# Separate statistics slots for the last group of graphs in the second layer norm's tail

A Trainium2 kernel in raw Bass, reviewed for correctness before it was run.

## The reference

~~~python
import numpy as np
import jax
import jax.numpy as jnp
def _softmax(x, axis=-1):
    return jax.nn.softmax(x, axis=axis)
def _gelu(x):
    return jax.nn.gelu(x, approximate=True)
def _silu(x):
    return jax.nn.silu(x)
def _sigmoid(x):
    return jax.nn.sigmoid(x)
def _layernorm(x, axis=-1, eps=1e-05):
    m = jnp.mean(x, axis=axis, keepdims=True)
    v = jnp.var(x, axis=axis, keepdims=True)
    return (x - m) / jnp.sqrt(v + eps)
def _scatter_add(tgt, idx, src, axis=0):
    return tgt.at[idx].add(src)
def _segment_sum(src, seg, n):
    return jax.ops.segment_sum(src, seg, n)
kernel_name = 'mk_adj_resnorm_d1_adj_r2_861b0e'
def setup_inputs(seed: int=0):
    np.random.seed(seed)
    _w = jnp.asarray
    def _rec_inputs():
        import jax
        import jax.numpy as jnp
        _gk = jax.random.key(seed)
        x = 7.22e-05 + 1 * jax.random.normal(jax.random.fold_in(_gk, 1), (64, 128, 256), jnp.float32)
        _a = jax.random.bernoulli(jax.random.fold_in(_gk, 2), 0.0625, (64, 128, 128))
        _a = jnp.logical_or(_a, jnp.swapaxes(_a, -1, -2))
        _a = jnp.logical_or(_a, jnp.eye(128, dtype=bool))
        _af = _a.astype(jnp.float32)
        _af = _af * jax.random.uniform(jax.random.fold_in(_gk, 3), (64, 128, 128), jnp.float32, 0.05, 1)
        adj = _af
        return (x, adj)
    x, adj = _rec_inputs()
    def _L0_gnn_setup():
        import jax, jax.numpy as jnp
        import numpy as np
        EPS_LN = 1e-05
        def hypergraph_conv(x, adj, W, b):
            N, C, _ = adj.shape
            H = (adj != 0).astype(x.dtype)
            w = adj.reshape(N, -1)[:, :C]
            xw = jnp.einsum('ncd,hd->nch', x, W)
            Dn = jnp.einsum('nce,ne->nc', H, w)
            Dn = jnp.where(Dn > 0, 1.0 / Dn, 0.0)
            Be = H.sum(axis=1)
            Be = jnp.where(Be > 0, 1.0 / Be, 0.0)
            m = Be[:, :, None] * jnp.einsum('nce,nch->neh', H, xw)
            out = Dn[:, :, None] * jnp.einsum('nce,neh->nch', H, m)
            return out + b
        def layer_norm(x, g, b):
            mu = jnp.mean(x, axis=-1, keepdims=True)
            var = jnp.var(x, axis=-1, keepdims=True)
            return (x - mu) * jax.lax.rsqrt(var + EPS_LN) * g + b
        key = jax.random.key(seed)
        ks = jax.random.split(key, 4)
        N, C, Din, Dh, Dout = (16, 512, 256, 512, 256)
        x = jax.random.normal(ks[0], (N, C, Din), dtype=jnp.float32)
        adj = jax.random.uniform(ks[1], (N, C, C), dtype=jnp.float32, minval=0.1, maxval=1.0)
        W1 = jax.random.normal(ks[2], (Dh, Din), dtype=jnp.float32) * (1.0 / np.sqrt(Din))
        b1 = jnp.zeros((Dh,), dtype=jnp.float32)
        gamma = jnp.ones((Dh,), dtype=jnp.float32)
        beta = jnp.zeros((Dh,), dtype=jnp.float32)
        W2 = jax.random.normal(ks[3], (Dout, Dh), dtype=jnp.float32) * (1.0 / np.sqrt(Dh))
        b2 = jnp.zeros((Dout,), dtype=jnp.float32)
        return {'x': x, 'adj': adj, 'W1': W1, 'b1': b1, 'gamma': gamma, 'beta': beta, 'W2': W2, 'b2': b2}
    _L0_gnn_all = _L0_gnn_setup()
    _L0_gnn_in = {k: v for k, v in _L0_gnn_all.items() if k in ('W1', 'b1', 'gamma', 'beta', 'W2', 'b2')}
    del _L0_gnn_all
    return {'x': x, 'adj': adj, 'L0_gnn_W1': _L0_gnn_in['W1'], 'L0_gnn_b1': _L0_gnn_in['b1'], 'L0_gnn_gamma': _L0_gnn_in['gamma'], 'L0_gnn_beta': _L0_gnn_in['beta'], 'L0_gnn_W2': _L0_gnn_in['W2'], 'L0_gnn_b2': _L0_gnn_in['b2']}
def reference(x, adj, L0_gnn_W1, L0_gnn_b1, L0_gnn_gamma, L0_gnn_beta, L0_gnn_W2, L0_gnn_b2):
    import jax
    import jax.numpy as jnp
    def _L0_gnn_ref(x, adj, W1, b1, gamma, beta, W2, b2):
        import jax, jax.numpy as jnp
        import numpy as np
        EPS_LN = 1e-05
        def hypergraph_conv(x, adj, W, b):
            N, C, _ = adj.shape
            H = (adj != 0).astype(x.dtype)
            w = adj.reshape(N, -1)[:, :C]
            xw = jnp.einsum('ncd,hd->nch', x, W)
            Dn = jnp.einsum('nce,ne->nc', H, w)
            Dn = jnp.where(Dn > 0, 1.0 / Dn, 0.0)
            Be = H.sum(axis=1)
            Be = jnp.where(Be > 0, 1.0 / Be, 0.0)
            m = Be[:, :, None] * jnp.einsum('nce,nch->neh', H, xw)
            out = Dn[:, :, None] * jnp.einsum('nce,neh->nch', H, m)
            return out + b
        def layer_norm(x, g, b):
            mu = jnp.mean(x, axis=-1, keepdims=True)
            var = jnp.var(x, axis=-1, keepdims=True)
            return (x - mu) * jax.lax.rsqrt(var + EPS_LN) * g + b
        h = jax.nn.relu(hypergraph_conv(x, adj, W1, b1))
        h = layer_norm(h, gamma, beta)
        y = hypergraph_conv(h, adj, W2, b2)
        return y + x
    x = _layernorm(x + _L0_gnn_ref(x, adj, L0_gnn_W1, L0_gnn_b1, L0_gnn_gamma, L0_gnn_beta, L0_gnn_W2, L0_gnn_b2), axis=-1)
    return x
_drawn_inputs = setup_inputs
def setup_inputs(seed=0):
    import zlib
    import numpy as np
    out = dict(_drawn_inputs(seed))
    spreads = {'L0_gnn_b1': (0.0, 0.1),
     'L0_gnn_gamma': (1.0, 0.2),
     'L0_gnn_beta': (0.0, 0.1),
     'L0_gnn_b2': (0.0, 0.342)}
    factors = {}
    for name, (base, spread) in spreads.items():
        noise = np.random.default_rng([zlib.crc32(name.encode()), seed]).standard_normal(out[name].shape)
        drawn = base * np.exp(spread * noise) if base else spread * noise
        out[name] = jnp.asarray(drawn.astype(out[name].dtype))
    for name, factor in factors.items():
        out[name] = (out[name] * factor).astype(out[name].dtype)
    return out
~~~

## The kernel before

This version passed the check below.

Parts that the change does not touch are left out, as marked.

~~~python
from contextlib import ExitStack
import concourse.bass as bass
from concourse import mybir
ALU = mybir.AluOpType
ACT = mybir.ActivationFunctionType
AX = mybir.AxisListType
F32 = mybir.dt.float32
F32R = mybir.dt.float32r
BF16 = mybir.dt.bfloat16
P = 128
PER = 4
BANK = 512
EPS = 1e-5
WARM_UP = 26
TINY = 1.1754944e-38
def hypergraph_block(nc, x, adj, W1, b1, gamma, beta, W2, b2, out):
    N, C, DIN = x.shape
    HID = W1.shape[0]
    DOUT = W2.shape[0]
    KD, KH = DIN // P, HID // P
    GROUPS = N // PER
    assert C == P and DIN == DOUT == 2 * P and HID == BANK and GROUPS % 2 == 0
# ... lines 23 to 26 left out
    with ExitStack() as ctx:
        def sb(name, shape, dt=F32):
            return ctx.enter_context(nc.sbuf_tensor(name, shape, dt))
        def sem(name):
            return ctx.enter_context(nc.semaphore(name))
# ... lines 32 to 34 left out
        ident_2 = sb("ident_2", [P, P])
        half_power = sb("half_power", [P, PER])
        w1_raw = sb("w1_raw", [P, KH, DIN])
        w2_raw = sb("w2_raw", [P, KD, HID])
# ... lines 39 to 49 left out
        b2_half = sb("b2_half", [P, DOUT])
        adj_sb = sb("adj_sb", [P, 2, PER, P])
        w_sb = sb("w_sb", [P, 2, PER, P])
        x_sb = sb("x_sb", [P, 2, PER, DIN])
        xb_sb = sb("xb_sb", [P, 2, PER, DIN])
        h_sb = sb("h_sb", [P, PER, P], BF16)
        hw_sb = sb("hw_sb", [P, PER, P])
        degree = sb("degree", [P, 4, PER])
        drow_sb = sb("drow_sb", [P, 2, PER, P])
        diag_sb = sb("diag_sb", [P, PER, P])
        ht_sb = sb("ht_sb", [P, PER, P])
        members = sb("members", [P, PER])
        binv = sb("binv", [P, 2, PER])
        htb_sb = sb("htb_sb", [P, PER, P])
        at_sb = sb("at_sb", [P, PER, P])
        at_hi = sb("at_hi", [P, 2, PER, P], F32R)
        at_lo = sb("at_lo", [P, 2, PER, P], F32R)
        u_hi = sb("u_hi", [P, KD, PER * P], F32R)
        u_lo = sb("u_lo", [P, KD, PER * P], F32R)
        r_sb = sb("r_sb", [P, KH, PER * P])
        r_hi = sb("r_hi", [P, KH, PER * P], F32R)
        r_lo = sb("r_lo", [P, KH, PER * P], F32R)
        sq_sb = sb("sq_sb", [P, KH, PER * P])
        pair_sb = sb("pair_sb", [P, 2, PER * P])
        q_sb = sb("q_sb", [P, PER * P])
        scratch = sb("scratch", [P, PER, P])
        sum_sq = sb("sum_sq", [P, PER])
        stat1 = sb("stat1", [P, 4, PER])
        rstd1 = sb("rstd1", [P, PER])
        g_sb = sb("g_sb", [P, PER, DOUT])
        g_hi = sb("g_hi", [P, PER, DOUT], F32R)
        g_lo = sb("g_lo", [P, PER, DOUT], F32R)
        z_sb = sb("z_sb", [P, 2, PER, DOUT])
        bn_sb = sb("bn_sb", [P, PER, 6])
        mv_sb = sb("mv_sb", [P, PER, 2])
        var2 = sb("var2", [P, PER])
        mean2 = sb("mean2", [P, PER])
        rstd2 = sb("rstd2", [P, PER])
        shift2 = sb("shift2", [P, PER])
        bank_h = ctx.enter_context(nc.psum_tensor("bank_h", [P, BANK], F32))
        bank_q = ctx.enter_context(nc.psum_tensor("bank_q", [P, BANK], F32))
        bank_v = ctx.enter_context(nc.psum_tensor("bank_v", [P, 2, BANK], F32))
        bank_g = ctx.enter_context(nc.psum_tensor("bank_g", [P, PER, BANK], F32))
        bank_h_bf = bank_h[:, :].bitcast(BF16)
        last_z = [bank[:, 0:DOUT] for bank in (bank_v[:, 0], bank_v[:, 1], bank_h, bank_q)]
        SUM = DOUT
        weights_in = [sem(f"weights_in{n}") for n in range(4)]
        adj_in = [sem("adj_in_even"), sem("adj_in_odd")]
        x_in = [sem("x_in_even"), sem("x_in_odd")]
        stored = [sem("stored_even"), sem("stored_odd")]
        consts_zeroed = sem("consts_zeroed")
        consts_ready = sem("consts_ready")
        vec_turned, vec_ready = sem("vec_turned"), sem("vec_ready")
        w1_turned, w1_hi_ready, w1_ready = sem("w1_turned"), sem("w1_hi_ready"), sem("w1_ready")
        w2_turned, w2_t_ready, w2_scaled = sem("w2_turned"), sem("w2_t_ready"), sem("w2_scaled")
        w2_added = sem("w2_added")
        w2_summed, w2_centred, w2_hi_ready = sem("w2_summed"), sem("w2_centred"), sem("w2_hi_ready")
        w2_ready, beta_ready, c2_made = sem("w2_ready"), sem("beta_ready"), sem("c2_made")
        c2_ready = sem("c2_ready")
        degree_summed, hw_ready = sem("degree_summed"), sem("hw_ready")
        degree_step, d_ready = sem("degree_step"), sem("d_ready")
        diag_ready, diag_summed, drow0_ready = sem("diag_ready"), sem("diag_summed"), sem("drow0_ready")
        rows_stored = sem("rows_stored")
        drow_in = [sem("drow_in_even"), sem("drow_in_odd")]
        h_turned = sem("h_turned")
        ht_ready, b_step, b_ready, htb_ready = sem("ht_ready"), sem("b_step"), sem("b_ready"), sem("htb_ready")
        h_ready, at_made, at_ready = sem("h_ready"), sem("at_made"), sem("at_ready")
        at_hi_ready, at_lo_ready = sem("at_hi_ready"), sem("at_lo_ready")
        g_hi_ready, g_lo_ready = sem("g_hi_ready"), sem("g_lo_ready")
        u_made, u_hi_ready, u_lo_ready = sem("u_made"), sem("u_hi_ready"), sem("u_lo_ready")
        v_made, relu_ready, sq_ready = sem("v_made"), sem("relu_ready"), sem("sq_ready")
        r_hi_ready, r_lo_ready = sem("r_hi_ready"), sem("r_lo_ready")
# ... lines 122 to 128 left out
        vector_passed = sem("vector_passed")
        var2_ready, rstd2_ready, shift2_ready = sem("var2_ready"), sem("rstd2_ready"), sem("shift2_ready")
        out_ready = sem("out_ready")
        def graph(n):
            return slice(n * P, (n + 1) * P)
        def graphs(half):
            return slice(0, PER) if half is None else slice(half * (PER // 2), (half + 1) * (PER // 2))
        def each(half):
            return range(PER)[graphs(half)]
# ... lines 138 to 147 left out
        d_rows = nc.dram_tensor("d_rows", [GROUPS, PER, P], F32, kind="Internal").ap()
        block = ctx.enter_context(nc.Block())
        @block.sync
        def _(sp):
# ... lines 152 to 163 left out
            def turn_d(j, odd, load=True):
# ... lines 165 to 171 left out
                sp.dma_start(drow_sb[:, odd], d_rows[bass.ds(j, 1)].to_broadcast([P, PER, P])).then_inc(drow_in[odd], 16)
            def store(i, odd, half=None):
                part, n = graphs(half), len(each(half))
                sp.wait_ge(out_ready, i + (half or 0) + 1)
                sp.dma_start(out_dram[:, bass.ds(i * PER + part.start, n)],
                             z_sb[:, odd, part]).then_inc(stored[odd], 16)
            load_adj(0, 0)
            sp.dma_start(w1_raw[:, :, :], W1.rearrange("(k p) d -> p k d", p=P)).then_inc(weights_in[1], 16)
# ... lines 180 to 207 left out
        def _(pe):
# ... lines 209 to 230 left out
            def make_v(i, k):
                if k < 2:
                    pe.wait_ge(u_lo_ready, i * KD + (k + 1))
                else:
                    pe.wait_ge(relu_ready, i * KH + (k - 1))
                terms = [(w, u, c) for c in range(KD) for w, u in ((w1_hi, u_hi), (w1_lo, u_hi), (w1_hi, u_lo))]
# ... lines 237 to 244 left out
            def start_g(i, n, chunks=range(KH)):
                for k in chunks:
                    pe.matmul(bank_g[:, n, 0:W2COLS], r_hi[:, k, graph(n)], w2_hi[:, k], start=(k == 0), stop=False)
                    pe.matmul(bank_g[:, n, 0:DOUT], r_hi[:, k, graph(n)], w2_lo[:, k], start=False, stop=False,
                              skip_group_check=True)
            def finish_g(i, n, last=False):
                if n == 0:
                    pe.wait_ge(r_lo_ready, (i + 1) * KH)
                for k in range(KH):
                    mm = pe.matmul(bank_g[:, n, 0:W2COLS], r_lo[:, k, graph(n)], w2_hi[:, k], start=False,
                                   stop=(k == KH - 1))
                if n == PER - 1 or (last and n == PER // 2 - 1):
                    mm.then_inc(g_made, 1)
            def turn_q(i):
                pe.wait_ge(q_ready, i + 1)
                if isinstance(i, int) and i == 0:
                    pe.wait_ge(drow0_ready, 1)
                else:
                    pe.wait_ge(q_summed, i)
                for n in range(PER):
# ... lines 265 to 307 left out
            def step(i, odd, first=False, ahead=2):
                if ahead:
                    turn_h(i + 1)
                for k in range(KH):
# ... lines 312 to 314 left out
                    if first and k == 1:
                        sum_w2()
                    if ahead and k == (KH - 1 if first else 2):
                        make_at(i + 1)
                if first:
# ... lines 320 to 322 left out
                    start_g(i, 0, range(KH // 2))
                else:
                    make_y(i - 1, 1 - odd, 0, lambda: pe.wait_ge(relu_ready, i * KH + 3))
                    pe.wait_ge(r_hi_ready, i * KH + 2)
# ... lines 327 to 333 left out
                if ahead:
                    if first:
                        make_u(i + 1, 1 - odd, lambda c: pe.wait_ge(relu_ready, KH - 1 + c))
                    else:
                        make_u(i + 1, 1 - odd, lambda c: pe.wait_ge(z_ready, i * 2 - 1 + c))
                if first:
                    pe.wait_ge(c2_ready, 1)
                    start_g(i, 1)
                finish_g(i, 1, last=not ahead)
                start_g(i, 2, range(KH // 2))
                if not ahead:
# ... lines 345 to 354 left out
            for n in range(PER):
                if n < 2:
                    pe.wait_ge(z_ready, (GROUPS - 1) * 2 - 1 + n)
                elif n == 3:
                    pe.wait_ge(q_summed, GROUPS)
                pe.matmul(last_z[n], ident_2[:, :], xb_sb[:, 1, n], start=True, stop=False)
            for half in range(2):
                pe.wait_ge(g_ready, (GROUPS - 1) * 2 + half + 1)
                for n in each(half):
                    mm = pe.matmul(last_z[n], at_sb[:, n], g_sb[:, n], start=False, stop=True)
                mm.then_inc(y_made, 1)
        @block.scalar
        def _(act):
            def sum_degree(j):
                act.wait_ge(hw_ready, j)
                act.wait_ge(d_ready, j)
                for n in range(PER):
                    ins = nc.scalar.activation(hw_sb[:, n], hw_sb[:, n], ACT.Copy,
                                               accum_out=degree[:, 0, n:n + 1])
                ins.then_inc(degree_summed, 1)
            def read_ht(j):
                act.wait_ge(h_turned, j + 1)
                act.wait_ge(at_made, j)
                act.wait_ge(b_ready, j)
                for n in range(PER):
                    ins = nc.scalar.activation(ht_sb[:, n], bank_h_bf[:, graph(n)], ACT.Copy,
                                               accum_out=members[:, n:n + 1])
                ins.then_inc(ht_ready, 1)
            def make_htb(j):
                act.wait_ge(b_ready, j + 1)
                act.wait_ge(at_made, j)
                for n in range(PER):
                    ins = nc.scalar.activation(htb_sb[:, n], ht_sb[:, n], ACT.Copy, scale=binv[:, 1, n:n + 1])
                ins.then_inc(htb_ready, 1)
            def read_at_hi(j, odd):
                act.wait_ge(at_ready, j + 1)
                if not isinstance(j, int) or j >= 2:
                    act.wait_ge(y_made, (j - 1) * 2)
                nc.scalar.activation(at_hi[:, odd].rearrange("p n c -> p (n c)"),
                                     at_sb[:, :, :].rearrange("p n c -> p (n c)"), ACT.Copy).then_inc(at_hi_ready, 1)
            def split_u(j):
                for c in range(KD):
                    act.wait_ge(u_made, j * KD + (c + 1))
                    nc.scalar.activation(u_hi[:, c], bank_v[:, c], ACT.Copy).then_inc(u_hi_ready, 1)
            def relu(i, k, first):
                act.wait_ge(v_made, i * KH + (k + 1))
                if not first:
                    act.wait_ge(r_lo_ready, i * KH + (k + 1 - KH))
                nc.scalar.activation(r_sb[:, k], bank_v[:, k % 2], ACT.Relu,
                                     bias=vec[:, k:k + 1]).then_inc(relu_ready, 1)
            def square(i, k, first):
                act.wait_ge(relu_ready, i * KH + (k + 1))
                if not first:
                    act.wait_ge(pairs_ready, i * 2 - k // 2)
                nc.scalar.activation(sq_sb[:, k], r_sb[:, k], ACT.Square).then_inc(sq_ready, 1)
            def normalise(i, odd):
                act.wait_ge(shift2_ready, i + 1)
                for n in range(PER):
                    ins = nc.scalar.activation(z_sb[:, odd, n], z_sb[:, odd, n], ACT.Identity,
                                               bias=shift2[:, n:n + 1], scale=rstd2[:, n:n + 1])
                ins.then_inc(out_ready, 1)
            def sum_q(i):
                act.wait_ge(q_turned, i + 1)
                if not isinstance(i, int) or i >= 1:
                    act.wait_ge(var1_ready, i)
                for n in range(PER):
                    ins = nc.scalar.activation(scratch[:, n], bank_q[:, graph(n)], ACT.Copy,
                                               accum_out=sum_sq[:, n:n + 1])
                ins.then_inc(q_summed, 1)
            row = adj[0:PER, 0, :].unsqueeze(0).to_broadcast([P, PER, P])
            act.dma_start(w_sb[:, 0], row).then_inc(adj_in[0], 16)
            for n, v in enumerate((b1, gamma, beta)):
                act.dma_start(vec_rows[n * KH:(n + 1) * KH, :],
                              v.rearrange("(k p) -> k p", p=P)).then_inc(weights_in[0], 16)
            read_ht(0)
            make_htb(0)
            act.wait_ge(diag_summed, 1)
            nc.scalar.activation(drow_sb[:, 0].rearrange("p n c -> p (n c)"), bank_q[:, :],
                                 ACT.Copy).then_inc(drow0_ready, 1)
            act.wait_ge(w1_turned, 1)
            nc.scalar.activation(w1_hi[:, :, :], bank_g[:, 0:KD], ACT.Copy).then_inc(w1_hi_ready, 1)
            act.wait_ge(vec_turned, 1)
            nc.scalar.activation(vec[:, :], bank_v[:, 0, 0:3 * KH], ACT.Copy).then_inc(vec_ready, 1)
            read_at_hi(0, 0)
            split_u(0)
            sum_degree(1)
            act.wait_ge(vec_ready, 1)
            def step(i, odd, first=False, ahead=2):
                if ahead and not first:
                    read_ht(i + 1)
                relu(i, 0, first)
                if first:
                    read_ht(1)
                elif ahead:
                    make_htb(i + 1)
                else:
                    square(i, 0, first)
                relu(i, 1, first)
# ... lines 453 to 484 left out
        def _(dve):
            def make_h(j, odd):
                dve.wait_ge(adj_in[odd], arrival(j, odd, 2))
                dve.wait_ge(h_turned, j)
                dve.wait_ge(degree_summed, j)
                nc.vector.tensor_scalar(h_sb[:, :, :], adj_sb[:, odd], 0.0, None,
                                        ALU.not_equal).then_inc(h_ready, 1)
            def guard_d(j):
                dve.wait_ge(degree_summed, j + 1)
                nc.vector.tensor_scalar(degree[:, 1], degree[:, 0], TINY, None, ALU.max).then_inc(degree_step, 1)
            def invert_d(j):
                dve.wait_ge(degree_step, j * 2 + 1)
                nc.vector.reciprocal(degree[:, 2], degree[:, 1]).then_inc(degree_step, 1)
            def select_d(j):
# ... lines 499 to 503 left out
                nc.vector.scalar_tensor_tensor(out=degree[:, 3], in0=degree[:, 0], scalar=0.0, in1=degree[:, 2],
                                               op0=ALU.is_gt, op1=ALU.mult).then_inc(d_ready, 1)
            def make_d(j):
                guard_d(j)
                invert_d(j)
                select_d(j)
            def make_b(j):
                dve.wait_ge(ht_ready, j + 1)
                nc.vector.tensor_scalar(binv[:, 0], members[:, :], 1.0, None, ALU.max).then_inc(b_step, 1)
                dve.wait_ge(b_step, j + 1)
                dve.wait_ge(htb_ready, j)
                nc.vector.reciprocal(binv[:, 1], binv[:, 0]).then_inc(b_ready, 1)
            def make_at_sb(j, odd):
                dve.wait_ge(at_made, j + 1)
                if isinstance(j, int) and j == 0:
                    dve.wait_ge(drow0_ready, 1)
                else:
                    dve.wait_ge(drow_in[odd], (j + odd) * 8)
                    dve.wait_ge(at_lo_ready, j)
                nc.vector.tensor_tensor(at_sb[:, :, :].rearrange("p n c -> p (n c)"), bank_h[:, :],
                                        drow_sb[:, odd].rearrange("p n c -> p (n c)"), ALU.mult).then_inc(at_ready, 1)
            def split_u(j, chunks=range(KD)):
                for c in chunks:
                    dve.wait_ge(u_hi_ready, j * KD + (c + 1))
                    nc.vector.tensor_tensor(u_lo[:, c], bank_v[:, c], u_hi[:, c].bitcast(F32),
                                            ALU.subtract).then_inc(u_lo_ready, 1)
            def make_var1(i, half=None):
                part, done = graphs(half), i + (half or 0)
                dve.wait_ge(g_made, done + 1)
                nc.vector.tensor_scalar(stat1[:, 0, part], bank_g[:, part, SUM], 1.0 / HID, None,
                                        ALU.mult).then_inc(stat1_step, 1)
                dve.wait_ge(stat1_step, done * 3 + 1)
                nc.vector.tensor_tensor(stat1[:, 1, part], stat1[:, 0, part], stat1[:, 0, part],
                                        ALU.mult).then_inc(stat1_step, 1)
                dve.wait_ge(q_summed, i + 1)
                dve.wait_ge(stat1_step, done * 3 + 2)
                nc.vector.scalar_tensor_tensor(out=stat1[:, 2, part], in0=sum_sq[:, part], scalar=1.0 / HID,
                                               in1=stat1[:, 1, part], op0=ALU.mult,
                                               op1=ALU.subtract).then_inc(stat1_step, 1)
                dve.wait_ge(stat1_step, done * 3 + 3)
                nc.vector.tensor_scalar(stat1[:, 3, part], stat1[:, 2, part], 0.0, EPS, ALU.max,
                                        ALU.add).then_inc(var1_ready, 1)
            def read_g(i, half=None):
                if isinstance(i, int) and i == 0:
                    dve.wait_ge(c2_ready, 1)
                else:
                    dve.wait_ge(y_made, i * 2)
                dve.wait_ge(rstd1_ready, i + (half or 0) + 1)
                for h in range(2) if half is None else (half,):
                    for n in each(h):
                        ins = nc.vector.scalar_tensor_tensor(out=g_sb[:, n], in0=bank_g[:, n, 0:DOUT],
                                                             scalar=rstd1[:, n:n + 1], in1=c2[:, :],
                                                             op0=ALU.mult, op1=ALU.add)
                    ins.then_inc(g_ready, 1)
            def split_g(i):
                for half in range(2):
                    dve.wait_ge(g_hi_ready, i * 2 + (half + 1))
                    nc.vector.tensor_tensor(g_lo[:, graphs(half)], g_sb[:, graphs(half)],
                                            g_hi[:, graphs(half)].bitcast(F32), ALU.subtract).then_inc(g_lo_ready, 1)
            def split_r(i, k):
                dve.wait_ge(r_hi_ready, i * KH + (k + 1))
                nc.vector.tensor_tensor(r_lo[:, k], r_sb[:, k], r_hi[:, k].bitcast(F32),
                                        ALU.subtract).then_inc(r_lo_ready, 1)
            def add_squares(i, last=False):
                for pair, done in ((0, 2), (1, 4)) if last else ((1, 3), (0, 4)):
                    dve.wait_ge(sq_ready, i * KH + done)
                    nc.vector.tensor_tensor(pair_sb[:, pair], sq_sb[:, 2 * pair], sq_sb[:, 2 * pair + 1],
                                            ALU.add).then_inc(pairs_ready, 1)
                dve.wait_ge(pairs_ready, i * 2 + 2)
                nc.vector.tensor_tensor(q_sb[:, :], pair_sb[:, 0], pair_sb[:, 1], ALU.add).then_inc(q_ready, 1)
            def make_z(i, odd, half):
                if half == 0:
                    if not isinstance(i, int) or i >= 2:
                        dve.wait_ge(stored[odd], (i - odd) * 8)
                    dve.wait_ge(xb_ready, i + 1)
                dve.wait_ge(y_made, i * 2 + (half + 1))
                pair = slice(2 * half, 2 * half + 2)
                nc.vector.scalar_tensor_tensor(out=z_sb[:, odd, pair].rearrange("p n d -> p (n d)"),
                                               in0=xb_sb[:, odd, pair].rearrange("p n d -> p (n d)"),
                                               scalar=2.0, in1=bank_v[:, half], op0=ALU.mult,
                                               op1=ALU.add).then_inc(z_ready, 1)
            def take_stats2(i, odd, half):
                dve.wait_ge(z_ready, i * 2 + (half + 1))
                for n in each(half):
                    ins = nc.vector.bn_stats(bn_sb[:, n], z_sb[:, odd, n])
                ins.then_inc(stats_ready, 1)
            def make_var2(i, half=None):
                part, done = graphs(half), i + (half or 0)
                dve.wait_ge(out_ready, i)
                dve.wait_ge(stats_ready, i * 2 + (2 if half is None else half + 1))
                if half is None:
                    dve.sem_inc(vector_passed, 1)
                for n in each(half):
                    ins = nc.vector.bn_aggr(mv_sb[:, n], bn_sb[:, n])
                ins.then_inc(mean2_ready, 1)
                dve.wait_ge(mean2_ready, done + 1)
                nc.vector.tensor_scalar(mean2[:, part], mv_sb[:, part, 0], -1.0, None, ALU.mult)
                nc.vector.tensor_scalar(var2[:, part], mv_sb[:, part, 1], EPS, None, ALU.add).then_inc(var2_ready, 1)
            make_h(0, 0)
            for n in range(PER):
                ins = nc.vector.scalar_tensor_tensor(out=hw_sb[:, n], in0=adj_sb[:, 0, n], scalar=0.0,
                                                     in1=w_sb[:, 0, n], op0=ALU.not_equal, op1=ALU.mult,
                                                     accum_out=degree[:, 0, n:n + 1])
            ins.then_inc(degree_summed, 1)
            make_d(0)
            dve.wait_ge(d_ready, 1)
            dve.wait_ge(consts_ready, 2)
            for n in range(PER):
                ins = nc.vector.tensor_scalar(diag_sb[:, n], ident[:, :], degree[:, 3, n:n + 1], None, ALU.mult)
            ins.then_inc(diag_ready, 1)
            make_b(0)
            make_at_sb(0, 0)
            dve.wait_ge(w1_hi_ready, 1)
            nc.vector.tensor_tensor(w1_lo[:, :, :], bank_g[:, 0:KD], w1_hi[:, :, :].bitcast(F32),
                                    ALU.subtract).then_inc(w1_ready, 1)
            make_h(1, 1)
            def scale_w2(chunks):
                dve.wait_ge(w2_turned, 1)
                dve.wait_ge(vec_ready, 1)
                for k in chunks:
                    ins = nc.vector.tensor_scalar(w2_g[:, k], bank_g[:, 2 + k // 2, (k % 2) * DOUT:(k % 2 + 1) * DOUT],
                                                  vec[:, KH + k:KH + k + 1], None, ALU.mult)
                ins.then_inc(w2_scaled, 1)
            scale_w2(range(KH // 2))
            split_u(0)
            scale_w2(range(KH // 2, KH))
            dve.wait_ge(w2_scaled, 2)
            nc.vector.tensor_tensor(w2_sum[:, :, :], w2_g[:, 0:2], w2_g[:, 2:4], ALU.add).then_inc(w2_added, 1)
            dve.wait_ge(w2_added, 1)
            nc.vector.tensor_tensor(w2_sum[:, 0], w2_sum[:, 0], w2_sum[:, 1], ALU.add).then_inc(w2_added, 1)
            make_b(1)
            make_d(1)
            def centre_w2():
                dve.wait_ge(w2_summed, 1)
                for k in range(KH):
                    ins = nc.vector.scalar_tensor_tensor(out=w2_g[:, k], in0=bank_g[:, 0, 0:DOUT],
                                                         scalar=-1.0 / HID, in1=w2_g[:, k], op0=ALU.mult, op1=ALU.add)
                ins.then_inc(w2_centred, 1)
            def split_w2():
                dve.wait_ge(w2_hi_ready, 1)
# ... lines 644 to 648 left out
            def step(i, odd, first=False, ahead=2):
                if first:
                    centre_w2()
                else:
                    make_var1(i - 1)
                    if ahead:
# ... lines 655 to 670 left out
                if first:
                    make_at_sb(1, 1)
                    read_c2()
                else:
                    if ahead:
                        make_z(i - 1, 1 - odd, 0)
                        make_z(i - 1, 1 - odd, 1)
                add_squares(i, last=not ahead)
                if ahead:
                    split_u(i + 1, [0])
                else:
                    make_z(i - 1, 1 - odd, 0)
                    make_z(i - 1, 1 - odd, 1)
                if not first:
                    take_stats2(i - 1, 1 - odd, 0)
                if ahead and not first:
                    take_stats2(i - 1, 1 - odd, 1)
                if ahead:
                    split_u(i + 1, [1])
                if ahead == 2:
                    make_d(i + 2)
            pipeline(dve, step)
            def take_last_stats2(half):
                dve.wait_ge(y_made, (GROUPS - 1) * 2 + (half + 1))
                if half == 0:
                    dve.wait_ge(mean2_ready, GROUPS - 1)
                for n in each(half):
                    ins = nc.vector.bn_stats(bn_sb[:, n], last_z[n])
                ins.then_inc(stats_ready, 1)
            make_var1(GROUPS - 1, 0)
            take_stats2(GROUPS - 2, 0, 1)
            make_var1(GROUPS - 1, 1)
            for half in range(2):
                read_g(GROUPS - 1, half)
            make_var2(GROUPS - 2)
            take_last_stats2(0)
            make_var2(GROUPS - 1, 0)
            take_last_stats2(1)
            make_var2(GROUPS - 1, 1)
            dve.wait_ge(stored[1], 8 * (GROUPS - 2))
            for half in range(2):
                dve.wait_ge(rstd2_ready, GROUPS + half)
                for n in each(half):
                    ins = nc.vector.tensor_scalar(z_sb[:, 1, n], last_z[n], mean2[:, n:n + 1],
                                                  rstd2[:, n:n + 1], ALU.add, ALU.mult)
                ins.then_inc(out_ready, 1)
        @block.gpsimd
        def _(pool):
            nc.gpsimd.memset(ident[:, :], 0.0).then_inc(consts_zeroed, 1)
            nc.gpsimd.memset(ident_b[:, :], 0.0).then_inc(consts_zeroed, 1)
            for n, m in enumerate((ident, ident_b)):
                pool.wait_ge(consts_zeroed, n + 1)
                nc.gpsimd.affine_select(out=m[:, :], in_=m[:, :], compare_op=ALU.not_equal, fill=1.0, base=0,
                                        pattern=[[-1, P]], channel_multiplier=1).then_inc(consts_ready, 1)
            nc.gpsimd.memset(half_power[:, :], -0.5)
            nc.gpsimd.memset(w2_hi[:, :, DOUT:W2COLS].bitcast(F32), 1.0)
            nc.gpsimd.memset(ones[:, :], 1.0).then_inc(consts_ready, 1)
            pool.wait_ge(consts_ready, 3)
            pool.wait_ge(vec_ready, 1)
            for k in range(KH):
                ins = nc.gpsimd.tensor_scalar(beta_b[:, k], ones[:, :], vec[:, 2 * KH + k:2 * KH + k + 1], 1.0,
                                              ALU.mult, ALU.mult)
            ins.then_inc(beta_ready, 1)
            pool.wait_ge(weights_in[3], 16)
            nc.gpsimd.tensor_scalar(b2_half[:, :], b2_half[:, :], 0.5, 1.0, ALU.mult,
                                    ALU.mult).then_inc(consts_ready, 1)
            nc.gpsimd.tensor_scalar(ident_2[:, :], ident[:, :], 2.0, 1.0, ALU.mult, ALU.mult).then_inc(consts_ready, 1)
            pool.wait_ge(consts_ready, 5)
            def multiply_w(j, odd):
                pool.wait_ge(h_ready, j + 1)
                pool.wait_ge(degree_summed, j)
                nc.gpsimd.tensor_tensor(hw_sb[:, :, :], h_sb[:, :, :], w_sb[:, odd], ALU.mult).then_inc(hw_ready, 1)
            def inverse_std1(i, half=None):
                part = graphs(half)
                pool.wait_ge(var1_ready, i + (half or 0) + 1)
                nc.gpsimd.tensor_tensor(rstd1[:, part], stat1[:, 3, part], half_power[:, part],
                                        ALU.pow).then_inc(rstd1_ready, 1)
            def add_b2(i, odd, y_before):
                pool.wait_ge(x_in[odd], arrival(i, odd, 1))
                if y_before is not None:
                    pool.wait_ge(z_ready, y_before)
                nc.gpsimd.tensor_tensor(xb_sb[:, odd], x_sb[:, odd],
                                        b2_half[:, :].unsqueeze(1).to_broadcast([P, PER, DOUT]),
                                        ALU.add).then_inc(xb_ready, 1)
            def split_r(i, k):
                pool.wait_ge(relu_ready, i * KH + (k + 1))
                pool.sem_inc(pool_passed, 1)
                nc.gpsimd.tensor_scalar(r_hi[:, k], r_sb[:, k], 1.0, 1.0, ALU.mult, ALU.mult).then_inc(r_hi_ready, 1)
            def split_g(i):
                for half in range(2):
                    pool.wait_ge(g_ready, i * 2 + (half + 1))
                    pool.sem_inc(pool_passed, 1)
                    nc.gpsimd.tensor_scalar(g_hi[:, graphs(half)], g_sb[:, graphs(half)], 1.0, 1.0, ALU.mult,
                                            ALU.mult).then_inc(g_hi_ready, 1)
            def split_at(j, odd):
                pool.wait_ge(at_hi_ready, j + 1)
                nc.gpsimd.tensor_tensor(at_lo[:, odd], at_sb[:, :, :], at_hi[:, odd].bitcast(F32),
                                        ALU.subtract).then_inc(at_lo_ready, 1)
            def inverse_std2(i, half=None):
                part, done = graphs(half), i + (half or 0)
                pool.wait_ge(var2_ready, done + 1)
                nc.gpsimd.tensor_tensor(rstd2[:, part], var2[:, part], half_power[:, part],
                                        ALU.pow).then_inc(rstd2_ready, 1)
                if half is not None:
                    return
                pool.wait_ge(rstd2_ready, done + 1)
                nc.gpsimd.tensor_tensor(shift2[:, part], mean2[:, part], rstd2[:, part],
                                        ALU.mult).then_inc(shift2_ready, 1)
            def step(i, odd, first=False, ahead=2):
                if not first:
                    inverse_std1(i - 1)
                split_r(i, 0)
                if not first:
                    split_g(i - 1)
                split_r(i, 1)
                split_r(i, 2)
                split_r(i, 3)
                if not isinstance(i, int) or i >= 2:
                    inverse_std2(i - 2)
                if ahead == 2:
                    multiply_w(i + 2, odd)
                add_b2(i, odd, None if first else i * 2 - 2)
                if ahead:
                    split_at(i + 1, 1 - odd)
            multiply_w(1, 1)
            split_at(0, 0)
            pipeline(pool, step)
            for half in range(2):
                inverse_std1(GROUPS - 1, half)
            inverse_std2(GROUPS - 2)
            for half in range(2):
                inverse_std2(GROUPS - 1, half)
_INS = ["x", "adj", "L0_gnn_W1", "L0_gnn_b1", "L0_gnn_gamma", "L0_gnn_beta", "L0_gnn_W2", "L0_gnn_b2"]
def kernel(**inputs):
    import numpy as _np
    import concourse.bacc as _bacc
    from concourse import mybir as _mybir
    from concourse.bass_utils import run_bass_kernel_spmd as _run
    nc = _bacc.Bacc("TRN2", target_bir_lowering=False, num_devices=1)
    arrays, args = {}, []
    for name in _INS:
        a = _np.ascontiguousarray(inputs[name])
        arrays[f"in_{name}_dram"] = a
        args.append(nc.dram_tensor(f"in_{name}_dram", a.shape, _mybir.dt.from_np(a.dtype), kind="ExternalInput").ap())
    args.append(nc.dram_tensor("out_dram", inputs["x"].shape, _mybir.dt.float32, kind="ExternalOutput").ap())
# ... lines 816 to 819 left out
~~~

## The change

The final layer norm keeps its mean, variance and reciprocal deviation in small per-group buffers, so the last group's statistics had to wait until ScalarE had normalised the group before it. The change gives `mv_sb`, `var2`, `mean2` and `rstd2` a second slot used only by the last group. VectorE can then drop the `out_ready` wait for that group, and its statistics overlap the previous group's normalisation. The steady-state loop keeps slot 0 and its existing wait.

~~~diff
--- before.py
+++ after.py
@@ -80,12 +80,12 @@
         g_hi = sb("g_hi", [P, PER, DOUT], F32R)
         g_lo = sb("g_lo", [P, PER, DOUT], F32R)
         z_sb = sb("z_sb", [P, 2, PER, DOUT])
         bn_sb = sb("bn_sb", [P, PER, 6])
-        mv_sb = sb("mv_sb", [P, PER, 2])
-        var2 = sb("var2", [P, PER])
-        mean2 = sb("mean2", [P, PER])
-        rstd2 = sb("rstd2", [P, PER])
+        mv_sb = sb("mv_sb", [P, 2, PER, 2])
+        var2 = sb("var2", [P, 2, PER])
+        mean2 = sb("mean2", [P, 2, PER])
+        rstd2 = sb("rstd2", [P, 2, PER])
         shift2 = sb("shift2", [P, PER])
         bank_h = ctx.enter_context(nc.psum_tensor("bank_h", [P, BANK], F32))
         bank_q = ctx.enter_context(nc.psum_tensor("bank_q", [P, BANK], F32))
         bank_v = ctx.enter_context(nc.psum_tensor("bank_v", [P, 2, BANK], F32))
@@ -410,9 +410,9 @@
             def normalise(i, odd):
                 act.wait_ge(shift2_ready, i + 1)
                 for n in range(PER):
                     ins = nc.scalar.activation(z_sb[:, odd, n], z_sb[:, odd, n], ACT.Identity,
-                                               bias=shift2[:, n:n + 1], scale=rstd2[:, n:n + 1])
+                                               bias=shift2[:, n:n + 1], scale=rstd2[:, 0, n:n + 1])
                 ins.then_inc(out_ready, 1)
             def sum_q(i):
                 act.wait_ge(q_turned, i + 1)
                 if not isinstance(i, int) or i >= 1:
@@ -588,18 +588,21 @@
                     ins = nc.vector.bn_stats(bn_sb[:, n], z_sb[:, odd, n])
                 ins.then_inc(stats_ready, 1)
             def make_var2(i, half=None):
                 part, done = graphs(half), i + (half or 0)
-                dve.wait_ge(out_ready, i)
+                last = 0 if half is None else 1
+                if half is None:
+                    dve.wait_ge(out_ready, i)
                 dve.wait_ge(stats_ready, i * 2 + (2 if half is None else half + 1))
                 if half is None:
                     dve.sem_inc(vector_passed, 1)
                 for n in each(half):
-                    ins = nc.vector.bn_aggr(mv_sb[:, n], bn_sb[:, n])
+                    ins = nc.vector.bn_aggr(mv_sb[:, last, n], bn_sb[:, n])
                 ins.then_inc(mean2_ready, 1)
                 dve.wait_ge(mean2_ready, done + 1)
-                nc.vector.tensor_scalar(mean2[:, part], mv_sb[:, part, 0], -1.0, None, ALU.mult)
-                nc.vector.tensor_scalar(var2[:, part], mv_sb[:, part, 1], EPS, None, ALU.add).then_inc(var2_ready, 1)
+                nc.vector.tensor_scalar(mean2[:, last, part], mv_sb[:, last, part, 0], -1.0, None, ALU.mult)
+                nc.vector.tensor_scalar(var2[:, last, part], mv_sb[:, last, part, 1], EPS, None,
+                                        ALU.add).then_inc(var2_ready, 1)
             make_h(0, 0)
             for n in range(PER):
                 ins = nc.vector.scalar_tensor_tensor(out=hw_sb[:, n], in0=adj_sb[:, 0, n], scalar=0.0,
                                                      in1=w_sb[:, 0, n], op0=ALU.not_equal, op1=ALU.mult,
@@ -710,10 +713,10 @@
             dve.wait_ge(stored[1], 8 * (GROUPS - 2))
             for half in range(2):
                 dve.wait_ge(rstd2_ready, GROUPS + half)
                 for n in each(half):
-                    ins = nc.vector.tensor_scalar(z_sb[:, 1, n], last_z[n], mean2[:, n:n + 1],
-                                                  rstd2[:, n:n + 1], ALU.add, ALU.mult)
+                    ins = nc.vector.tensor_scalar(z_sb[:, 1, n], last_z[n], mean2[:, 1, n:n + 1],
+                                                  rstd2[:, 1, n:n + 1], ALU.add, ALU.mult)
                 ins.then_inc(out_ready, 1)
         @block.gpsimd
         def _(pool):
             nc.gpsimd.memset(ident[:, :], 0.0).then_inc(consts_zeroed, 1)
@@ -767,15 +770,16 @@
                 nc.gpsimd.tensor_tensor(at_lo[:, odd], at_sb[:, :, :], at_hi[:, odd].bitcast(F32),
                                         ALU.subtract).then_inc(at_lo_ready, 1)
             def inverse_std2(i, half=None):
                 part, done = graphs(half), i + (half or 0)
+                last = 0 if half is None else 1
                 pool.wait_ge(var2_ready, done + 1)
-                nc.gpsimd.tensor_tensor(rstd2[:, part], var2[:, part], half_power[:, part],
+                nc.gpsimd.tensor_tensor(rstd2[:, last, part], var2[:, last, part], half_power[:, part],
                                         ALU.pow).then_inc(rstd2_ready, 1)
                 if half is not None:
                     return
                 pool.wait_ge(rstd2_ready, done + 1)
-                nc.gpsimd.tensor_tensor(shift2[:, part], mean2[:, part], rstd2[:, part],
+                nc.gpsimd.tensor_tensor(shift2[:, part], mean2[:, 0, part], rstd2[:, 0, part],
                                         ALU.mult).then_inc(shift2_ready, 1)
             def step(i, odd, first=False, ahead=2):
                 if not first:
                     inverse_std1(i - 1)
~~~

## The check

The check is the build for the chip, then a run in the instruction-level simulator with its race detector on. The run must end, and the outputs must be finite and agree with the reference within bounds. The ways it can end:

A. it passes
B. a data race: two accesses to the same memory (SBUF, PSUM or DRAM) that nothing orders, a PSUM bank conflict among them
C. a semaphore race: a wait that different increments can meet, or an increment or clear that is not ordered with a wait and can change what the wait sees
D. deadlock or hang: instructions wait on each other for ever, whether the build finds the cycle, the simulator stops, or the run times out
E. NaN or inf turns up in an output or on the way
F. wrong values: finite, but they differ from the reference by more than the check allows
G. a read of memory that was never written or still holds another tile's data, or an access out of bounds
H. the build refuses the kernel: no space, an operand or instruction that the hardware rules do not allow, or a check of the builder such as low-precision accumulation
I. the chip stops the program with an error

## The review, before the run

Numbers: N = 64, PER = 4, so GROUPS = 16. The last two groups are 14 (slot 0 of `z_sb`) and 15 (slot 1).

**Buffers with two slots: safe.**
- Group 14 writes `mv_sb[:, 0]`, `mean2[:, 0]` and `var2[:, 0]` under `dve.wait_ge(out_ready, i)`, as before.
- Group 15 touches only index 1, so `normalise(14)` can still be reading `rstd2[:, 0]`.
- `shift2` keeps one slot. The halved calls return before writing it.
- All producers and consumers were converted: `normalise` and `shift2` use 0, the final `tensor_scalar` uses 1. Nothing is read unwritten.

**`bn_sb`: safe.** `take_last_stats2(0)` waits for `mean2_ready` at 15, which is `bn_aggr` of group 14. Each later half waits for its own `stats_ready`.

**Counts: safe.**
- `mean2_ready` and `var2_ready` reach 15 after group 14, then 16 and 17.
- `inverse_std2(15, half)` waits for `var2_ready` at 16 and 17.
- The final writes wait for `rstd2_ready` at 16 and 17. No wait is left unmet.

**Shapes, space, banks: safe.** The new views have the old shapes, and the growth is 80 bytes per partition. The tail's PSUM accesses still follow `y_made`, and `normalise` touches only SBUF.

**`z_sb[:, 1]`: safe.** `dve.wait_ge(stored[1], 8 * (GROUPS - 2))` is 112, or seven stores, the last of them group 13.

**`out_ready`: the least trusted place.** Two engines increment it. ScalarE's `normalise` does so for groups 0 to 14, taking it to 15. VectorE's last loop then adds two, for 16 and 17. SyncE's `store` waits with `sp.wait_ge(out_ready, i + (half or 0) + 1)`: 15 for group 14, 16 and 17 for the halves of group 15. Those thresholds identify data only if ScalarE's fifteenth increment precedes VectorE's first.

Before the change, `make_var2(15, half)` executed `dve.wait_ge(out_ready, 15)`. That protected the small buffers and also put VectorE's increments behind `normalise(14)`. The wait is now skipped when `half` is given. The remaining VectorE waits after `make_var2(14)` do not replace it:
- `y_made` at 31 and 32 comes from TensorE, which waits for `g_ready`, `z_ready` and `q_summed` at 16. That last count is ScalarE's `sum_q(15)`. It must precede `normalise(14)`, because `make_var1(15)` needs it before VectorE can reach `make_var2(14)`.
- `stats_ready` and `mean2_ready` are VectorE's own.
- `rstd2_ready` at 16 and 17 comes from GpSimd, which waits only for `var2_ready`. It issues `shift2` for group 14 earlier but does not wait for ScalarE to use it.
- `stored[1]` at 112 needs `out_ready` at 14 only.

So `normalise(14)` and VectorE's final writes both descend from `make_var2(14)` with no edge between them. With `out_ready` at 14, VectorE's first increment can make it 15 and release the store of group 14 while ScalarE is still rewriting `z_sb[:, 0]`. Two VectorE increments make 16 and release the next store early as well.

**Timing.** ScalarE has four activations of 256 elements, roughly 1.6 µs by the cost formula in the Trainium skill's "VectorE: DVE Perf Modes" page. VectorE has four `bn_stats`, the aggregations and two output writes, nearer 3 µs. ScalarE probably wins in the simulator, so wrong values or a visibly early store are less likely. The order still rests on timing alone, and a race detector should report that the wait at 15 can be met by either engine's increment.

**Numerics.** The arithmetic is unchanged.

Chances: A 11%, B 9%, C 75%, D 1%, E 0.5%, F 2%, G 0.5%, H 0.5%, I 0.5%.

Forecast: C

## The result

The version failed with a semaphore race.

~~~text
SemaphoreRace: SP (I-207) waits for semaphore $177 out_ready >= 15, which can be met by Activation (I-1925) (incremented it to 15) and also by DVE (I-2705) (incremented it to 16), DVE (I-2708) (incremented it to 17): on hardware the wait may pass after either.
~~~

## The repair

A later version passed the same check. Against the failing version:

~~~diff
--- before.py
+++ after.py
@@ -122,19 +122,19 @@
         pairs_ready = sem("pairs_ready")
         q_ready, q_turned, q_summed = sem("q_ready"), sem("q_turned"), sem("q_summed")
         g_made, stat1_step, var1_ready, rstd1_ready = sem("g_made"), sem("stat1_step"), sem("var1_ready"), sem("rstd1_ready")
         g_ready, y_made = sem("g_ready"), sem("y_made")
         xb_ready, z_ready = sem("xb_ready"), sem("z_ready")
         stats_ready, mean2_ready = sem("stats_ready"), sem("mean2_ready")
         pool_passed = sem("pool_passed")
         vector_passed = sem("vector_passed")
         var2_ready, rstd2_ready, shift2_ready = sem("var2_ready"), sem("rstd2_ready"), sem("shift2_ready")
-        out_ready = sem("out_ready")
+        out_ready, last_out_ready = sem("out_ready"), sem("last_out_ready")
         def graph(n):
             return slice(n * P, (n + 1) * P)
         def graphs(half):
             return slice(0, PER) if half is None else slice(half * (PER // 2), (half + 1) * (PER // 2))
         def each(half):
             return range(PER)[graphs(half)]
         def arrival(i, odd, times):
             return (i - odd) * (8 * times) + 16 * times
         def pipeline(eng, step):
@@ -166,19 +166,22 @@
                 with nc.allow_non_contiguous_dma(reason="2 KB in all"):
                     sp.dma_start(d_rows[bass.ds(j, 1)].rearrange("o n c -> c (o n)"),
                                  degree[:, 3]).then_inc(rows_stored, 16)
                 if load:
                     load_adj(j + 2, odd)
                 sp.wait_ge(rows_stored, j * 16)
                 sp.dma_start(drow_sb[:, odd], d_rows[bass.ds(j, 1)].to_broadcast([P, PER, P])).then_inc(drow_in[odd], 16)
             def store(i, odd, half=None):
                 part, n = graphs(half), len(each(half))
-                sp.wait_ge(out_ready, i + (half or 0) + 1)
+                if half is None:
+                    sp.wait_ge(out_ready, i + 1)
+                else:
+                    sp.wait_ge(last_out_ready, half + 1)
                 sp.dma_start(out_dram[:, bass.ds(i * PER + part.start, n)],
                              z_sb[:, odd, part]).then_inc(stored[odd], 16)
             load_adj(0, 0)
             sp.dma_start(w1_raw[:, :, :], W1.rearrange("(k p) d -> p k d", p=P)).then_inc(weights_in[1], 16)
             sp.dma_start(w2_raw[:, :, :], W2.rearrange("(k p) h -> p k h", p=P)).then_inc(weights_in[2], 16)
             load_x(0, 0)
             load_adj(1, 1)
             sp.dma_start(b2_half[:, :], b2.unsqueeze(0).to_broadcast([P, DOUT])).then_inc(weights_in[3], 16)
             load_x(1, 1)
@@ -710,19 +713,19 @@
             make_var2(GROUPS - 1, 0)
             take_last_stats2(1)
             make_var2(GROUPS - 1, 1)
             dve.wait_ge(stored[1], 8 * (GROUPS - 2))
             for half in range(2):
                 dve.wait_ge(rstd2_ready, GROUPS + half)
                 for n in each(half):
                     ins = nc.vector.tensor_scalar(z_sb[:, 1, n], last_z[n], mean2[:, 1, n:n + 1],
                                                   rstd2[:, 1, n:n + 1], ALU.add, ALU.mult)
-                ins.then_inc(out_ready, 1)
+                ins.then_inc(last_out_ready, 1)
         @block.gpsimd
         def _(pool):
             nc.gpsimd.memset(ident[:, :], 0.0).then_inc(consts_zeroed, 1)
             nc.gpsimd.memset(ident_b[:, :], 0.0).then_inc(consts_zeroed, 1)
             for n, m in enumerate((ident, ident_b)):
                 pool.wait_ge(consts_zeroed, n + 1)
                 nc.gpsimd.affine_select(out=m[:, :], in_=m[:, :], compare_op=ALU.not_equal, fill=1.0, base=0,
                                         pattern=[[-1, P]], channel_multiplier=1).then_inc(consts_ready, 1)
             nc.gpsimd.memset(half_power[:, :], -0.5)
~~~

## Which parts matter

Each of these was run through the same check:

- only the part of the repair at lines 131 to 131 (from `out_ready = sem("out_ready")`) of the failing version: failed with a semaphore race, as before
- the repair without its part at lines 175 to 175 (from `sp.wait_ge(out_ready, i + (half or 0) + 1)`) of the failing version: deadlocked ("DeadlockException: Deadlock detected! / simulate(): machine quiescent with 5 timeline(s) still parked — deadlock: /   core 0 I-209: parked on SemWait { wait: SyncWait { sync_type: semaphore, id: 177, ant_name: Some("out_ready"), wait_mode: sem_ge_imm, wait_value: Some(16), wait_reg: None }, receive_overhead_ns: 0 }")
- the repair without its part at lines 719 to 719 (from `ins.then_inc(out_ready, 1)`) of the failing version: failed with a semaphore race, as before

## Why

**The lines.** The change puts VectorE's wait behind a condition:

`if half is None:`
`    dve.wait_ge(out_ready, i)`

The last group's two calls, `make_var2(GROUPS - 1, 0)` and `make_var2(GROUPS - 1, 1)`, pass a half, so they no longer wait on `out_ready`. That wait did two jobs. It protected the small statistics buffers, which the second slot now does. It also placed VectorE's own increments of `out_ready` behind ScalarE's fifteenth, and nothing took over that job.

**The count.** N is 64 and PER is 4, so GROUPS is 16.
- `normalise` on ScalarE adds one to `out_ready` for each of groups 0 to 14, up to 15.
- VectorE's closing loop adds one for each half of group 15.
- `store` waits with `sp.wait_ge(out_ready, i + (half or 0) + 1)`: 15 for group 14, then 16 and 17 for the halves of group 15.

VectorE still waits for 14 in `make_var2(GROUPS - 2)`. After that, its waits on `y_made`, `stats_ready`, `mean2_ready`, `rstd2_ready` and `stored[1]` none of them depend on `normalise(14)`. With the count at 14, either ScalarE's increment or VectorE's first can make it 15.

The message shows this. In the simulated run ScalarE brought the count to 15 and VectorE to 16 and 17, the intended order. The detector objects that nothing forces that order: the wait "can be met by Activation (I-1925) (incremented it to 15) and also by DVE (I-2705)". In the earlier version VectorE could not increment before the count had reached 15, and that version passed.

**The repair.** It gives the last group its own semaphore, `last_out_ready`. After that ScalarE is the only engine shown to increment `out_ready`, so 15 means `normalise(14)` is done. Only VectorE increments `last_out_ready`, in its own program order, so 1 and 2 identify the two halves. This cures the fault rather than silencing the check, since each threshold now names one producer. It also keeps the overlap that the change was after.

**The parts.**
- Declaring the semaphore alone failed as before, since nothing used it.
- Without the change to `then_inc`, the race remained, because VectorE still raised `out_ready`.
- Without the change to `store`, the run deadlocked. In code order SyncE's wait for 16 stands in `store`, and VectorE's increments stand in its closing loop. Those increments went to `last_out_ready`, so `out_ready` ended at 15 and SyncE stayed parked at 16.

The wait and the increment must therefore move together, and both need the declaration.

The second slots in `mv_sb`, `var2`, `mean2` and `rstd2` did not cause the fault, and the repair keeps them. Putting `dve.wait_ge(out_ready, GROUPS - 1)` before VectorE's closing loop should also restore the order, at the cost of some overlap (not run).

**Not settled.** No run shows VectorE's increment arriving first or an output coming out wrong. How close the two engines come on hardware is not shown.

## On a chip

It could do harm: if VectorE's first increment came before ScalarE's fifteenth, SyncE could start storing group 14 from `z_sb[:, 0]` while `normalise(14)` was still rewriting it in place, and un-normalised values could reach the output without an error. This rests on the code and on the Trainium skill's page "Trainium Architecture — The Big Picture", by which engines run in parallel and synchronise only through semaphores. How likely that order is on hardware is not shown.

## The review in hindsight

The review was right in cause and letter. The deciding step was to ask what else the deleted wait had ordered: it "also put VectorE's increments behind `normalise(14)`". It then went through VectorE's remaining waits one by one and found none that depended on `normalise(14)`. The timing estimate, that ScalarE probably wins in the simulator, fits the counts of 15, 16 and 17 in the message, and the review did not take that likely order for a guarantee.

One sentence is wrong: "Two VectorE increments make 16 and release the next store early as well." VectorE reaches its increments only after the count is at least 14. From 14, a count of 16 takes two of the three remaining increments. VectorE's second cannot precede its first, so any such two include VectorE's first, which marks half 0 as written. A count of 17 takes all three. Only the store of group 14 can therefore run before its data is ready. Listing the possible orders of the three increments would have shown this.

## What to carry to other kernels

Before removing a wait because its buffer now has two slots, list everything else the wait ordered, including later increments by the same engine. Where two engines increment one counting semaphore and nothing orders their increments, check for each threshold which sets of increments can meet it: here 15 could be met without ScalarE's fifteenth. A run in which they arrive in the right order does not show that anything forces that order. Giving each producer its own semaphore removed that doubt here, but the waits and the increments must be moved together: here, moving only the increment deadlocked and moving only the wait left the race.
